# A change to a kernel

A Trainium2 kernel in Tile for eight cores. Each change is traced through the code before it is run; then its result is given, and at the end why.

## The inputs

From the reference program:

~~~python
kernel_name = 'mk_seq_preln_d2_jaxref_r8_156705'
~~~

The reference program's inputs, by name, type and shape, before any split over the cores:

~~~text
L0_attn_x: bfloat16 [2, 512, 512]
L0_attn_Wq: bfloat16 [512, 512]
L0_attn_Wk: bfloat16 [512, 128]
L0_attn_Wv: bfloat16 [512, 128]
L0_attn_Wo: bfloat16 [512, 512]
L0_ffn_w1q: bfloat16 [1376, 128]
L0_ffn_a1: bfloat16 [2, 512]
L0_ffn_b1: bfloat16 [1376, 2]
L0_ffn_w3q: bfloat16 [1376, 128]
L0_ffn_a3: bfloat16 [2, 512]
L0_ffn_b3: bfloat16 [1376, 2]
L0_ffn_w2q: bfloat16 [512, 344]
L0_ffn_a2: bfloat16 [2, 1376]
L0_ffn_b2: bfloat16 [512, 2]
L1_attn_wq: bfloat16 [512, 4096]
L1_attn_wk: bfloat16 [512, 1024]
L1_attn_wv: bfloat16 [512, 1024]
L1_attn_wo: bfloat16 [4096, 512]
L1_ffn_w_gate_up: bfloat16 [2752, 512]
L1_ffn_w_down: bfloat16 [512, 1376]
~~~

## The kernel

This version passes the check below.

~~~python
import numpy as np
import ml_dtypes
import concourse.bass as bass
from concourse import mybir
A = mybir.AluOpType
AF = mybir.ActivationFunctionType
BF = mybir.dt.bfloat16
F32 = mybir.dt.float32
NPBF = ml_dtypes.bfloat16
ALL8 = ("core_a", "core_b", "hbm")
GROUPS = [list(range(8))]
NEG = -1.0e30
EPS = 1e-5
KO = [0, 512, 896, 1152]
def input_shard_spec():
    return {
        "L0_attn_x": ("core_a", None, None),
        "L1_attn_wq": (None, ALL8),
        "L1_attn_wk": (None, ALL8),
        "L1_attn_wv": (None, ALL8),
        "L1_ffn_w_gate_up": (ALL8, None),
        "L1_ffn_w_down": (ALL8, None),
    }
def _tables():
    t = np.arange(512, dtype=np.float32)
    inv0 = (1.0 / 500000.0 ** (np.arange(0, 16, 2, dtype=np.float32) / 16)).astype(np.float32)
    f0 = t[:, None] * inv0[None, :]
    c0, s0 = np.cos(f0), np.sin(f0)
    rope0 = np.concatenate([c0, c0, s0, -s0], axis=1).astype(np.float32)
    HD = 128
    inv = 1.0 / 500000.0 ** (np.arange(0, HD, 2, dtype=np.float64) / HD)
    wl = 2.0 * np.pi / inv
    smooth = (1024 / wl - 1.0) / (4.0 - 1.0)
    sc = np.where(wl > 1024.0, inv / 8.0, inv)
    mid = (wl <= 1024.0) & (wl >= 256.0)
    sc = np.where(mid, (1 - smooth) * inv / 8.0 + smooth * inv, sc).astype(np.float32)
    f1 = sc[:, None] * t[None, :]
    cos1 = np.concatenate([np.cos(f1), np.cos(f1)], axis=0)
    sin1 = np.concatenate([np.sin(f1), -np.sin(f1)], axis=0)
    own = np.zeros((8, 128, 32), np.float32)
    msk = np.zeros((8, 128, 128), np.float32)
    for c in range(8):
        j = c % 4
        for i in range(4):
            for r in range(32):
                own[c, i * 32 + r] = rope0[i * 128 + 32 * j + r]
        for r in range(32):
            row = np.where(np.arange(128) > 32 * j + r, NEG, 0.0)
            for h in range(4):
                msk[c, h * 32 + r] = row
    mask1 = np.where(np.arange(128)[None, :] > np.arange(128)[:, None], NEG, 0.0)
    return dict(
        rope0=rope0,
        own=own.reshape(1024, 32),
        msk=msk.reshape(1024, 128).astype(NPBF),
        cs1=np.stack([cos1, sin1], axis=1).reshape(128, 1024).astype(NPBF),
        cst=np.concatenate([np.eye(128), np.kron(np.ones((4, 4)), np.eye(32)), mask1], axis=1).astype(NPBF),
    )
def kernel(tc, ins, outs):
    nc = tc.nc
    out = outs[0]
    T = _tables()
    d_rope0 = nc.inline_tensor(T["rope0"], name="rope0_tab")
    d_own = nc.inline_tensor(T["own"], name="own_tab")
    d_msk = nc.inline_tensor(T["msk"], name="msk_tab")
    d_cs1 = nc.inline_tensor(T["cs1"], name="cs1_tab")
    d_cst = nc.inline_tensor(T["cst"], name="cst_tab")
    x = ins["L0_attn_x"]
    from contextlib import ExitStack
    with ExitStack() as es:
        es.enter_context(nc.allow_low_precision(reason="bf16 operands, fp32 accumulation"))
        es.enter_context(nc.allow_non_contiguous_dma(reason="tiny lora factors"))
        P = es.enter_context(tc.sbuf_pool(name="persist", bufs=1))
        W = es.enter_context(tc.sbuf_pool(name="work", bufs=2))
        psA = es.enter_context(tc.psum_pool(name="psA", bufs=3))
        psB = es.enter_context(tc.psum_pool(name="psB", bufs=2))
        psC = es.enter_context(tc.psum_pool(name="psC", bufs=2))
        psP = es.enter_context(tc.psum_pool(name="psP", bufs=1))
        def pA():
            return psA.tile([128, 512], F32, name="pA")
        def pB():
            return psB.tile([128, 512], F32, name="pB")
        def pC():
            return psC.tile([128, 512], F32, name="pC")
        def pCb():
            return psC.tile([128, 1024], BF, name="pC")
        def pP():
            return psP.tile([128, 512], F32, name="pP")
        def pPb():
            return psP.tile([128, 1024], BF, name="pP")
        pid = nc.partition_id()
        offj = (pid % 4) * 32
        xb = P.tile([128, 4, 512], BF, name="xb", tag="e0")
        xo = P.tile([128, 512], BF, name="xo")
        cst = P.tile([128, 384], BF, name="cst")
        ident, A32, mask1 = cst[:, 0:128], cst[:, 128:256], cst[:, 256:384]
        for i in range(4):
            eng = nc.sync if i % 2 == 0 else nc.scalar
            eng.dma_start(out=xb[:, i, :], in_=x[0, i * 128 : (i + 1) * 128, :])
        nc.scalar.dma_start(out=cst[:], in_=d_cst[:])
        wkv = P.tile([128, 4, 256], BF, name="wkv")
        nc.sync.dma_start(out=wkv[:, :, 0:128], in_=ins["L0_attn_Wk"].rearrange("(c p) d -> p c d", p=128))
        nc.scalar.dma_start(out=wkv[:, :, 128:256], in_=ins["L0_attn_Wv"].rearrange("(c p) d -> p c d", p=128))
        rope0 = P.tile([128, 4, 32], F32, name="rope0")
        nc.sync.dma_start(out=rope0[:], in_=d_rope0.rearrange("(i p) f -> p i f", p=128))
        wq0 = P.tile([128, 4, 512], BF, name="wq0", tag="e2")
        nc.sync.dma_start(out=wq0[:], in_=ins["L0_attn_Wq"].rearrange("(c p) d -> p c d", p=128))
        ropeo = P.tile([128, 32], F32, name="ropeo")
        nc.gpsimd.dma_start(out=ropeo[:], in_=d_own[bass.ds(pid * 128, 128), :])
        mt0 = P.tile([128, 512], BF, name="mt0")
        maskB = mt0[:, 384:512]
        nc.gpsimd.dma_start(out=maskB, in_=d_msk[bass.ds(pid * 128, 128), :])
        wgu_s = P.tile([128, 3, 512], BF, name="wgu_s", tag="k3")
        wgu = ins["L1_ffn_w_gate_up"]
        nc.sync.dma_start(out=wgu_s[:, 0:2, :], in_=wgu[0:256, :].rearrange("(t p) d -> p t d", p=128))
        nc.sync.dma_start(out=wgu_s[0:88, 2, :], in_=wgu[256:344, :])
        wd_s = P.tile([64, 1376], BF, name="wd_s", tag="k4")
        nc.sync.dma_start(out=wd_s[:], in_=ins["L1_ffn_w_down"][:, :])
        w13 = P.tile([128, 2, 11, 128], BF, name="w13", tag="e5")
        for g, nm in enumerate(("L0_ffn_w1q", "L0_ffn_w3q")):
            nc.sync.dma_start(out=w13[:, g, 0:10, :], in_=ins[nm][0:1280, :].rearrange("(t p) d -> p t d", p=128))
            nc.sync.dma_start(out=w13[0:96, g, 10, :], in_=ins[nm][1280:1376, :])
        w2s = P.tile([128, 4, 344], BF, name="w2s")
        nc.sync.dma_start(out=w2s[:], in_=ins["L0_ffn_w2q"].rearrange("(t p) f -> p t f", p=128))
        wo0 = P.tile([128, 4, 512], BF, name="wo0", tag="e3")
        wo0v = ins["L0_attn_Wo"].rearrange("(k h d) n -> k h d n", k=8, h=4)
        for k in range(8):
            nc.sync.dma_start(out=wo0[16 * k : 16 * k + 16, :, :], in_=wo0v[k].rearrange("h d n -> d h n"))
        a13 = P.tile([4, 512], BF, name="a13")
        b13 = P.tile([4, 2, 1376], BF, name="b13", tag="e4")
        nc.gpsimd.memset(b13[:], 0.0)
        for g, (na, nb) in enumerate((("L0_ffn_a1", "L0_ffn_b1"), ("L0_ffn_a3", "L0_ffn_b3"))):
            nc.sync.dma_start(out=a13[2 * g : 2 * g + 2, :], in_=ins[na][:, :])
            nc.sync.dma_start(out=b13[2 * g : 2 * g + 2, g, :], in_=ins[nb].rearrange("f c -> c f"))
        a2s = P.tile([2, 1376], BF, name="a2s")
        b2t = P.tile([2, 512], BF, name="b2t")
        nc.sync.dma_start(out=a2s[:], in_=ins["L0_ffn_a2"][:, :])
        nc.sync.dma_start(out=b2t[:], in_=ins["L0_ffn_b2"].rearrange("f c -> c f"))
        wq1 = P.tile([128, 4, 512], BF, name="wq1")
        nc.sync.dma_start(out=wq1[:], in_=ins["L1_attn_wq"].rearrange("(c p) d -> p c d", p=128))
        wkv1 = P.tile([128, 4, 256], BF, name="wkv1")
        nc.sync.dma_start(out=wkv1[:, :, 0:128], in_=ins["L1_attn_wk"].rearrange("(c p) d -> p c d", p=128))
        nc.sync.dma_start(out=wkv1[:, :, 128:256], in_=ins["L1_attn_wv"].rearrange("(c p) d -> p c d", p=128))
        cs1 = P.tile([128, 2, 512], BF, name="cs1")
        nc.sync.dma_start(out=cs1[:], in_=d_cs1.rearrange("p (c t) -> p c t", c=2))
        wo1t = P.tile([128, 32, 512], BF, name="wo1t")
        wov = ins["L1_attn_wo"].rearrange("(h p) n -> p h n", p=128)
        def wo1(hd):
            return wo1t[:, hd, :]
        half = P.tile([128, 4], F32, name="half")
        nc.vector.memset(half[:], -0.5)
        Kp = P.tile([128, 4, 8, 32], BF, name="Kp", tag="k0")
        nc.vector.memset(Kp[:], 0.0)
        nc.vector.memset(Kp[:, :, :, 16:17], -1.0)
        Qp = P.tile([128, 2, 4, 4, 32], BF, name="Qp", tag="k1")
        nc.vector.memset(Qp[:], 0.0)
        mp = P.tile([128, 2, 4, 128], BF, name="mp", tag="k2")
        nc.gpsimd.memset(mp[:], 0.0)
        Va = P.tile([128, 4, 8, 17], BF, name="Va")
        nc.gpsimd.memset(Va[:, :, :, 16:17], 1.0)
        nc.gpsimd.memset(mt0[:, 0:384], 0.0)
        mt1 = P.tile([128, 512], BF, name="mt1")
        Va1 = P.tile([128, 2, 4, 128], BF, name="Va1")
        def layernorm(src, dst):
            st = W.tile([128, 6], F32, name="st", bufs=4)
            mv = W.tile([128, 2], F32, name="mv", bufs=4)
            rs = W.tile([128, 1], F32, name="rs", bufs=4)
            nc.vector.bn_stats(out=st[:], in_=src)
            nc.vector.bn_aggr(out=mv[:], in_=st[:])
            nc.vector.tensor_scalar(rs[:], mv[:, 1:2], EPS, None, op0=A.add)
            nc.gpsimd.tensor_tensor(rs[:], rs[:], half[:, 0:1], op=A.pow)
            nc.vector.tensor_scalar(dst, src, mv[:, 0:1], rs[:], op0=A.subtract, op1=A.mult)
        def transpose4(src, dst, eng):
            pt = pCb()
            for c in range(4):
                nc.tensor.transpose(pt[:, c * 128 : (c + 1) * 128], src[:, c * 128 : (c + 1) * 128], ident)
            pv = pt[:, 0:512].rearrange("p (c t) -> p c t", c=4)
            if eng == "v":
                nc.vector.tensor_copy(dst, pv)
            else:
                nc.scalar.copy(dst, pv)
        xT = P.tile([128, 4, 512], BF, name="xT", tag="e1")
        xoT = P.tile([128, 4, 128], BF, name="xoT")
        KT = [P.tile([128, 512], BF, name=f"KT{g}") for g in range(2)]
        QT = [P.tile([128, 4, 4, 32], BF, name=f"QT{g}") for g in range(2)]
        QTa = [P.tile([128, 4, 4, 32], BF, name=f"QTa{g}") for g in range(2)]
        mv0 = P.tile([128, 4, 2], F32, name="mv0")
        rs0 = P.tile([128, 4], F32, name="rs0")
        for i2 in range(2):
            for i in (2 * i2, 2 * i2 + 1):
                st = W.tile([128, 6], F32, name="st", bufs=4)
                nc.vector.bn_stats(out=st[:], in_=xb[:, i, :])
                nc.vector.bn_aggr(out=mv0[:, i, :], in_=st[:])
            i = 2 * i2
            nc.vector.tensor_scalar(rs0[:, i : i + 2], mv0[:, i : i + 2, 1], EPS, None, op0=A.add)
            nc.gpsimd.tensor_tensor(rs0[:, i : i + 2], rs0[:, i : i + 2], half[:, 0:2], op=A.pow)
        for i2 in range(2):
            kv = pA()
            for ii in range(2):
                i = 2 * i2 + ii
                xn = W.tile([128, 512], BF, name="xn", tag="xn", bufs=3)
                nc.vector.tensor_scalar(xn[:], xb[:, i, :], mv0[:, i, 0:1], rs0[:, i : i + 1], op0=A.subtract, op1=A.mult)
                transpose4(xn, xT[:, :, i * 128 : (i + 1) * 128], "s")
                for c in range(4):
                    nc.tensor.matmul(kv[:, ii * 256 : ii * 256 + 256], lhsT=xT[:, c, i * 128 : (i + 1) * 128], rhs=wkv[:, c, :], start=(c == 0), stop=(c == 3))
            kvv = kv[:].rearrange("p (i v k d) -> p i v k d", i=2, v=2, k=8)
            t1 = W.tile([128, 512], F32, name="rt1", tag="f32", bufs=4)
            t2 = W.tile([128, 512], F32, name="rt2", tag="f32", bufs=4)
            t1v = t1[:, 0:256].rearrange("p (i k d) -> p i k d", i=2, k=8)
            t2v = t2[:, 0:256].rearrange("p (i k d) -> p i k d", i=2, k=8)
            tab = rope0[:, 2 * i2 : 2 * i2 + 2, :]
            nc.vector.tensor_tensor(t1v, kvv[:, :, 0], tab[:, :, 0:16].unsqueeze(2).to_broadcast([128, 2, 8, 16]), op=A.mult)
            nc.vector.tensor_tensor(t2v, kvv[:, :, 0], tab[:, :, 16:32].unsqueeze(2).to_broadcast([128, 2, 8, 16]), op=A.mult)
            kd = Kp[:, 2 * i2 : 2 * i2 + 2]
            nc.vector.tensor_tensor(kd[..., 0:8], t1v[..., 0:8], t2v[..., 8:16], op=A.add)
            nc.vector.tensor_tensor(kd[..., 8:16], t1v[..., 8:16], t2v[..., 0:8], op=A.add)
            nc.scalar.copy(Va[:, 2 * i2 : 2 * i2 + 2, :, 0:16], kvv[:, :, 1])
        jv = nc.vector.snap((nc.vector.partition_id() % 4) * 32)
        for c in range(4):
            nc.vector.tensor_copy(
                xoT[:, c, :].rearrange("p (i r) -> p i r", i=4),
                xT[:, c, :].rearrange("p (i t) -> p i t", i=4)[:, :, bass.ds(jv, 32)],
            )
        qps = pA()
        for c in range(4):
            nc.tensor.matmul(qps[:], lhsT=xoT[:, c, :], rhs=wq0[:, c, :], start=(c == 0), stop=(c == 3))
        qv = qps[:].rearrange("p (n d) -> p n d", n=32)
        t1 = W.tile([128, 512], F32, name="rt1", tag="f32", bufs=4)
        t2 = W.tile([128, 512], F32, name="rt2", tag="f32", bufs=4)
        t1v = t1[:].rearrange("p (n d) -> p n d", n=32)
        t2v = t2[:].rearrange("p (n d) -> p n d", n=32)
        nc.vector.tensor_tensor(t1v, qv, ropeo[:, 0:16].unsqueeze(1).to_broadcast([128, 32, 16]), op=A.mult)
        nc.vector.tensor_tensor(t2v, qv, ropeo[:, 16:32].unsqueeze(1).to_broadcast([128, 32, 16]), op=A.mult)
        for g in range(2):
            qd = Qp[:, g].rearrange("p h s d -> p s h d")
            w1 = t1v[:, 16 * g : 16 * g + 16, :].rearrange("p (s h) d -> p s h d", h=4)
            w2 = t2v[:, 16 * g : 16 * g + 16, :].rearrange("p (s h) d -> p s h d", h=4)
            nc.vector.tensor_tensor(qd[..., 0:8], w1[..., 0:8], w2[..., 8:16], op=A.add)
            nc.vector.tensor_tensor(qd[..., 8:16], w1[..., 8:16], w2[..., 0:8], op=A.add)
        for i in range(4):
            nc.gpsimd.dma_start(out=xo[32 * i : 32 * i + 32, :], in_=x[0, bass.ds(offj + i * 128, 32), :])
        nc.gpsimd.memset(mt1[:, 0:384], 0.0)
        nc.gpsimd.tensor_copy(mt1[:, 384:512], mask1)
        for g in range(2):
            pt = pCb()
            for i in range(4):
                nc.tensor.transpose(pt[:, i * 128 : (i + 1) * 128], Kp[:, i, 4 * g : 4 * g + 4, :], ident)
            nc.scalar.copy(KT[g][:], pt[:, 0:512])
            pq = pCb()
            for h in range(4):
                nc.tensor.transpose(pq[:, h * 128 : (h + 1) * 128], Qp[:, g, h, :, :], ident)
            nc.vector.tensor_copy(
                QT[g][:].rearrange("p i h r -> p h i r"),
                pq[:, 0:512].rearrange("p (h i r) -> p h i r", h=4, i=4),
            )
        def gather(dst, src, pattern):
            with tc.collective(replica_groups=GROUPS, shared_outs=[dst], sems=1) as cc:
                (recv,) = cc.sems
                n = cc.remote_dma_broadcast_einops(dst, src, remote_sem=recv, repeat=pattern)
                cc.wait_inc(recv, n, acquire=[dst])
        cn = P.tile([128, 4, 8, 16], BF, name="cn")
        for g in range(2):
            for i in range(4):
                N = (i + 1) * 128
                for s in range(4):
                    sp = pA()
                    nc.tensor.matmul(sp[:, 0:N], lhsT=QT[g][32 * s : 32 * s + 32, i, :, :], rhs=KT[g][32 * s : 32 * s + 32, 0:N], start=True, stop=True)
                    scr = W.tile([128, 512], BF, name="scr")
                    nc.vector.tensor_tensor_reduce(
                        out=scr[:, 0:N], in0=sp[:, 0:N], in1=mt0[:, 512 - N : 512], scale=1.0, scalar=-3.0e38,
                        op0=A.add, op1=A.max, accum_out=mp[:, g, i, 32 * s + 16 : 32 * s + 17],
                    )
            pm = pCb()
            for i in range(4):
                nc.tensor.transpose(pm[:, i * 128 : (i + 1) * 128], mp[:, g, i, :], ident)
            nc.vector.tensor_tensor(
                QTa[g][:].rearrange("p i h r -> p (i h r)"), QT[g][:].rearrange("p i h r -> p (i h r)"), pm[:, 0:512], op=A.add
            )
        pre1 = P.tile([128, 4, 344], BF, name="pre1")
        for c2 in range(2):
            pw = pPb()
            for cc in range(2):
                c = c2 * 2 + cc
                for t, M in enumerate((128, 128, 88)):
                    o = cc * 344 + t * 128
                    nc.tensor.transpose(pw[:, o : o + M], wgu_s[0:M, t, c * 128 : (c + 1) * 128], ident[0:M, 0:M])
            nc.scalar.copy(pre1[:, 2 * c2 : 2 * c2 + 2, :], pw[:, 0:688].rearrange("p (c f) -> p c f", c=2))
        pre1d = P.tile([128, 11, 64], BF, name="pre1d")
        nc.gpsimd.memset(pre1d[:, 10, :], 0.0)
        pw = pPb()
        for it in range(11):
            M = min(128, 1376 - it * 128)
            nc.tensor.transpose(pw[0:M, it * 64 : it * 64 + 64], wd_s[:, it * 128 : it * 128 + M], ident[0:64, 0:64])
        nc.scalar.mul(pre1d[:, 0:10, :], pw[:, 0:640].rearrange("p (c f) -> p c f", f=64), 0.5)
        nc.scalar.mul(pre1d[0:96, 10, :], pw[0:96, 640:704], 0.5)
        Wgu1 = P.tile([128, 4, 2752], BF, name="Wgu1")
        Wd1 = P.tile([128, 11, 512], BF, name="Wd1")
        with tc.collective(replica_groups=GROUPS, shared_outs=[Wgu1[:], Wd1[:]], sems=2) as cc:
            r1, r2 = cc.sems
            n1 = cc.remote_dma_broadcast_einops(Wgu1[:], pre1[:], remote_sem=r1, repeat="R p c f -> S p c (R f)")
            n2 = cc.remote_dma_broadcast_einops(Wd1[:], pre1d[:], remote_sem=r2, repeat="R p c f -> S p c (R f)")
            cc.wait_inc(r1, n1, acquire=[Wgu1[:]])
            cc.wait_inc(r2, n2, acquire=[Wd1[:]])
        w1T = P.tile([128, 2, 1376], BF, name="w1T")
        for g in range(2):
            for lo, hi in ((0, 8), (8, 11)):
                pw = pPb()
                for it in range(lo, hi):
                    M = min(128, 1376 - it * 128)
                    nc.tensor.transpose(pw[:, (it - lo) * 128 : (it - lo) * 128 + M], w13[0:M, g, it, :], ident[0:M, 0:M])
                n = min(hi * 128, 1376) - lo * 128
                nc.scalar.copy(w1T[:, g, lo * 128 : lo * 128 + n], pw[:, 0:n])
        w2T = P.tile([128, 3, 512], BF, name="w2T")
        pw = pPb()
        for t in range(2):
            for k in range(4):
                nc.tensor.transpose(pw[:, t * 512 + k * 128 : t * 512 + k * 128 + 128], w2s[:, k, t * 128 : t * 128 + 128], ident)
        nc.scalar.mul(w2T[:, 0:2, :], pw[:].rearrange("p (t n) -> p t n", t=2), 0.5)
        pw = pPb()
        for k in range(4):
            nc.tensor.transpose(pw[0:88, k * 128 : k * 128 + 128], w2s[:, k, 256:344], ident)
        for c in range(4):
            nc.tensor.transpose(pw[:, 512 + 4 * c : 516 + 4 * c], a13[:, c * 128 : c * 128 + 128], ident[0:4, 0:4])
        for q in range(4):
            for t, M in enumerate((128, 128, 88)):
                o = 528 + (q * 3 + t) * 2
                nc.tensor.transpose(pw[0:M, o : o + 2], a2s[:, q * 344 + t * 128 : q * 344 + t * 128 + M], ident[0:2, 0:2])
        nc.scalar.mul(w2T[0:88, 2, :], pw[0:88, 0:512], 0.5)
        aT = P.tile([128, 4, 4], BF, name="aT")
        nc.vector.tensor_copy(aT[:], pw[:, 512:528].rearrange("p (c f) -> p c f", c=4))
        a2T = P.tile([128, 4, 3, 2], BF, name="a2T")
        a2v = pw[:, 528:552].rearrange("p (q t f) -> p q t f", q=4, t=3)
        nc.vector.tensor_copy(a2T[:, :, 0:2, :], a2v[:, :, 0:2, :])
        nc.vector.tensor_copy(a2T[0:88, :, 2, :], a2v[0:88, :, 2, :])
        nc.sync.dma_start(out=wo1t[:, 0:16, :], in_=wov[:, 0:16, :])
        nc.sync.dma_start(out=wo1t[:, 16:32, :], in_=wov[:, 16:32, :])
        for g in range(2):
            PTs = []
            for s in range(4):
                PT = W.tile([128, 1280], BF, name="PT0", tag="PT", bufs=4)
                PTs.append(PT)
            for kt in range(4):
                N = 512 - 128 * kt
                for s in range(4):
                    st = pB()
                    nc.tensor.matmul(st[:, 0:N], lhsT=KT[g][32 * s : 32 * s + 32, kt * 128 : (kt + 1) * 128],
                                     rhs=QTa[g][32 * s : 32 * s + 32, kt:4, :, :], start=True, stop=False)
                    nc.tensor.matmul(st[:, 0:128], lhsT=mt0[32 * s : 32 * s + 32, 384:512], rhs=A32[32 * s : 32 * s + 32, :], start=False, stop=True)
                    nc.scalar.activation(PTs[s][:, KO[kt] : KO[kt] + N], st[:, 0:N], AF.Exp, scale=0.25)
            cp = pC()
            for s in range(4):
                for i in range(4):
                    o = (s * 4 + i) * 17
                    for kt in range(i + 1):
                        nc.tensor.matmul(cp[:, o : o + 17], lhsT=PTs[s][:, KO[kt] + (i - kt) * 128 : KO[kt] + (i - kt + 1) * 128],
                                         rhs=Va[:, kt, 4 * g + s, :], start=(kt == 0), stop=(kt == i))
            cpv = cp[:, 0:272].rearrange("p (s i d) -> p s i d", s=4, i=4)
            rec = W.tile([128, 4, 4, 1], F32, name="rec0")
            nc.vector.reciprocal(rec[:], cpv[:, :, :, 16:17])
            for s in range(4):
                nc.vector.tensor_tensor(cn[:, :, 4 * g + s, :], cpv[:, s, :, 0:16], rec[:, s, :, :].to_broadcast([128, 4, 16]), op=A.mult)
        pt = pCb()
        for i in range(4):
            nc.tensor.transpose(pt[:, i * 128 : (i + 1) * 128], cn[:, i, :, :], ident)
        cT = P.tile([128, 4, 4, 32], BF, name="cT")
        nc.vector.tensor_copy(cT[:].rearrange("p h i r -> p i h r"), pt[:, 0:512].rearrange("p (i h r) -> p i h r", i=4, h=4))
        op = pC()
        for h in range(4):
            nc.tensor.matmul(op[:], lhsT=cT[:, h, :, :], rhs=wo0[:, h, :], start=(h == 0), stop=(h == 3))
        x1 = P.tile([128, 512], F32, name="x1")
        nc.vector.tensor_tensor(x1[:], op[:], xo[:], op=A.add)
        def ffn(xin, xout, Wg, Wu, Wd, tag):
            xn = W.tile([128, 512], BF, name="xn", tag="xn", bufs=3)
            layernorm(xin, xn[:])
            xnT = W.tile([128, 4, 128], BF, name="fxT")
            transpose4(xn, xnT[:], "v")
            hT = P.tile([128, 11, 128], BF, name="hT", tag="k4")
            for b0 in range(0, 11, 4):
                tiles = list(range(b0, min(b0 + 4, 11)))
                gp, up = pA(), pB()
                for it in tiles:
                    M = min(128, 1376 - it * 128)
                    o = (it - b0) * 128
                    for (ps, Wm) in ((gp, Wg), (up, Wu)):
                        for c in range(4):
                            nc.tensor.matmul(ps[0:M, o : o + 128], lhsT=Wm[:, c, it * 128 : it * 128 + M], rhs=xnT[:, c, :], start=(c == 0), stop=(c == 3))
                full = [it for it in tiles if it < 10]
                parts = [(128, 0, len(full) * 128, b0)]
                if 10 in tiles:
                    parts.append((96, len(full) * 128, len(full) * 128 + 128, 10))
                for (M, lo, hi, it0) in parts:
                    th = W.tile([128, 512], F32, name="th", tag="f32", bufs=4)
                    nc.scalar.activation(th[0:M, lo:hi], gp[0:M, lo:hi], AF.Tanh, scale=0.5)
                    tg = W.tile([128, 512], F32, name="tg", tag="f32", bufs=4)
                    nc.vector.scalar_tensor_tensor(tg[0:M, lo:hi], th[0:M, lo:hi], 1.0, gp[0:M, lo:hi], op0=A.add, op1=A.mult)
                    hv = hT[0:M, it0 : it0 + (hi - lo) // 128, :].rearrange("p a t -> p (a t)")
                    nc.vector.tensor_tensor(hv, tg[0:M, lo:hi], up[0:M, lo:hi], op=A.mult)
            yp = pC()
            for it in range(11):
                M = min(128, 1376 - it * 128)
                nc.tensor.matmul(yp[:], lhsT=hT[0:M, it, :], rhs=Wd[0:M, it, :], start=(it == 0), stop=(it == 10))
            nc.vector.tensor_tensor(xout, yp[:], xin, op=A.add)
        x2 = P.tile([128, 512], F32, name="x2", tag="k2")
        xn = W.tile([128, 512], BF, name="xn", tag="xn", bufs=3)
        layernorm(x1[:], xn[:])
        pt = pCb()
        for c in range(4):
            nc.tensor.transpose(pt[:, c * 128 : (c + 1) * 128], xn[:, c * 128 : (c + 1) * 128], ident)
        xnT = W.tile([128, 4, 128], BF, name="fxT")
        nc.vector.tensor_copy(xnT[:], pt[:, 0:512].rearrange("p (c t) -> p c t", c=4))
        px = pC()
        for c in range(4):
            nc.tensor.matmul(px[:, 0:128], lhsT=xn[:, c * 128 : (c + 1) * 128], rhs=ident, start=(c == 0), stop=(c == 3))
        xsT = P.tile([128, 128], BF, name="xsT")
        nc.scalar.copy(xsT[:], px[:, 0:128])
        pu = pC()
        for c in range(4):
            nc.tensor.matmul(pu[0:4, 0:128], lhsT=aT[:, c, :], rhs=xnT[:, c, :], start=(c == 0), stop=(c == 3))
        u4 = P.tile([4, 128], BF, name="u4")
        nc.scalar.mul(u4[:], pu[0:4, 0:128], 0.5)
        h0 = P.tile([128, 3, 4, 128], BF, name="h0", tag="k3")
        hs = P.tile([128, 3, 128], BF, name="hs")
        for t, M in enumerate((128, 128, 88)):
            gp, up = pA(), pB()
            for q in range(4):
                o = q * 344 + t * 128
                for g, ps in ((0, gp), (1, up)):
                    nc.tensor.matmul(ps[0:M, q * 128 : q * 128 + 128], lhsT=w1T[:, g, o : o + M], rhs=xsT[:], start=True, stop=False)
                    nc.tensor.matmul(ps[0:M, q * 128 : q * 128 + 128], lhsT=b13[:, g, o : o + M], rhs=u4[:], start=False, stop=True)
            th = W.tile([128, 512], F32, name="th", tag="f32", bufs=4)
            nc.scalar.activation(th[0:M, :], gp[0:M, :], AF.Tanh, scale=0.5)
            tg = W.tile([128, 512], F32, name="tg", tag="f32", bufs=4)
            nc.vector.scalar_tensor_tensor(tg[0:M, :], th[0:M, :], 1.0, gp[0:M, :], op0=A.add, op1=A.mult)
            nc.vector.tensor_tensor(h0[0:M, t].rearrange("p q n -> p (q n)"), tg[0:M, :], up[0:M, :], op=A.mult)
            ht = W.tile([128, 2, 128], BF, name="ht")
            nc.vector.tensor_tensor(ht[0:M], h0[0:M, t, 0:2, :], h0[0:M, t, 2:4, :], op=A.add)
            nc.vector.tensor_tensor(hs[0:M, t, :], ht[0:M, 0, :], ht[0:M, 1, :], op=A.add)
        pu = pC()
        for t, M in enumerate((128, 128, 88)):
            for q in range(4):
                nc.tensor.matmul(pu[0:2, 0:128], lhsT=a2T[0:M, q, t, :], rhs=h0[0:M, t, q, :], start=(t == 0 and q == 0), stop=(t == 2 and q == 3))
        u2 = P.tile([2, 128], BF, name="u2")
        nc.scalar.mul(u2[:], pu[0:2, 0:128], 0.25)
        yp = pC()
        for t, M in enumerate((128, 128, 88)):
            nc.tensor.matmul(yp[:], lhsT=hs[0:M, t, :], rhs=w2T[0:M, t, :], start=(t == 0), stop=False)
        nc.tensor.matmul(yp[:], lhsT=u2[:], rhs=b2t[:], start=False, stop=True)
        nc.vector.tensor_tensor(x2[:], yp[:], x1[:], op=A.add)
        xn = W.tile([128, 512], BF, name="xn", tag="xn", bufs=3)
        layernorm(x2[:], xn[:])
        xs = P.tile([128, 4, 128], BF, name="xs")
        transpose4(xn, xs[:], "v")
        xg = P.tile([128, 16, 8, 32], BF, name="xg", tag="xgfin")
        xsv = xs[:].rearrange("p c (i r) -> p (c i) r", r=32)
        with tc.collective(replica_groups=GROUPS, shared_outs=[xg[:]], sems=1) as cc:
            n = cc.remote_dma_broadcast_einops(xg[:, 0:8], xsv[:, 0:8], remote_sem=cc.sems[0], repeat="R p f r -> S p f R r")
            n += cc.remote_dma_broadcast_einops(xg[:, 8:16], xsv[:, 8:16], remote_sem=cc.sems[0], repeat="R p f r -> S p f R r")
            cc.wait_inc(cc.sems[0], n, acquire=[xg[:]])
        KT1 = P.tile([128, 2, 512], BF, name="KT1", tag="k0")
        QT1t = [P.tile([128, 2, 2, 512], BF, name=f"QT1_{q}", tag=f"e{1 + q}") for q in range(2)]
        QT1 = [QT1t[h // 2][:, h % 2] for h in range(4)]
        def xview(b, c):
            return xg[:, 4 * c : 4 * c + 4, 4 * b : 4 * b + 4, :]
        def proj_rope(wsl, b, dst):
            ps = pA()
            for c in range(4):
                nc.tensor.matmul(ps[:], lhsT=wsl(c), rhs=xview(b, c), start=(c == 0), stop=(c == 3))
            qb = W.tile([128, 512], BF, name="qb", bufs=3)
            nc.scalar.copy(qb[:], ps[:])
            t1 = W.tile([128, 512], BF, name="qt1", bufs=3)
            t2 = W.tile([128, 512], BF, name="qt2", bufs=3)
            nc.gpsimd.tensor_tensor(t1[:], qb[:], cs1[:, 0, :], op=A.mult)
            nc.vector.tensor_tensor(t2[0:64, :], qb[64:128, :], cs1[64:128, 1, :], op=A.mult)
            nc.vector.tensor_tensor(t2[64:128, :], qb[0:64, :], cs1[0:64, 1, :], op=A.mult)
            nc.vector.tensor_tensor(dst, t1[:], t2[:], op=A.add)
        sendt = [P.tile([128, 2, 8, 128], BF, name="send01", tag="e0"), P.tile([128, 2, 8, 128], BF, name="send23", tag="e4")]
        recvt = [P.tile([128, 2, 8, 128], BF, name="recv01", tag="e3"), P.tile([128, 2, 8, 128], BF, name="recv23", tag="e5")]
        send = [sendt[h // 2][:, h % 2] for h in range(4)]
        recv = [recvt[h // 2][:, h % 2] for h in range(4)]
        SC1 = float(1.0 / np.sqrt(128.0))
        for b in range(2):
            proj_rope(lambda c: wkv1[:, c, 0:128], b, KT1[:, b, :])
            vp = pB()
            for i in range(4):
                for c in range(4):
                    nc.tensor.matmul(vp[:, i * 128 : (i + 1) * 128], lhsT=xg[:, 4 * c + i, 4 * b : 4 * b + 4, :].rearrange("p R r -> p (R r)"), rhs=wkv1[:, c, 128:256], start=(c == 0), stop=(c == 3))
            nc.scalar.copy(Va1[:, b], vp[:].rearrange("p (i d) -> p i d", i=4))
        for h in range(4):
            for b in range(2):
                proj_rope(lambda c: wq1[:, c, h * 128 : (h + 1) * 128], b, QT1[h][:, b, :])
        wop = pP()
        def wo_part(h):
            for c in range(8):
                nc.tensor.matmul(wop[:], lhsT=recv[h][:, c, :], rhs=wo1(4 * c + h), start=(h == 0 and c == 0), stop=(h == 3 and c == 7))
        with tc.collective(replica_groups=GROUPS, shared_outs=recv, sems=4) as cc:
            for h in range(4):
                for b in range(2):
                    nm = W.tile([128, 4], F32, name="nm", bufs=3)
                    ls = W.tile([128, 4], F32, name="ls", bufs=3)
                    PT = W.tile([128, 4, 512], BF, name="PT1", tag="PT", bufs=4)
                    for qt in range(4):
                        N = (qt + 1) * 128
                        sp = pA()
                        nc.tensor.matmul(sp[:, 0:N], lhsT=QT1[h][:, b, qt * 128 : (qt + 1) * 128], rhs=KT1[:, b, 0:N], start=True, stop=True)
                        sm = W.tile([128, 512], F32, name="sm", tag="f32", bufs=4)
                        nc.vector.tensor_tensor_reduce(
                            out=sm[:, 0:N], in0=sp[:, 0:N], in1=mt1[:, 512 - N : 512], scale=-SC1, scalar=3.0e38,
                            op0=A.add, op1=A.min, accum_out=nm[:, qt : qt + 1],
                        )
                        pe = W.tile([128, 512], BF, name="pe", tag="xn", bufs=3)
                        nc.scalar.activation(pe[:, 0:N], sm[:, 0:N], AF.Exp, scale=-1.0, bias=nm[:, qt : qt + 1], accum_out=ls[:, qt : qt + 1])
                        nc.vector.reciprocal(ls[:, qt : qt + 1], ls[:, qt : qt + 1])
                        dg = W.tile([128, 128], BF, name="dg", bufs=3)
                        nc.gpsimd.tensor_scalar(dg[:], ident, ls[:, qt : qt + 1], None, op0=A.mult)
                        pt = pB()
                        for kt in range(qt + 1):
                            nc.tensor.matmul(pt[:, kt * 128 : kt * 128 + 128], lhsT=pe[:, kt * 128 : kt * 128 + 128], rhs=dg[:], start=True, stop=True)
                        dst = PT[:, 0 : qt + 1, qt * 128 : qt * 128 + 128]
                        src = pt[:, 0:N].rearrange("p (k q) -> p k q", q=128)
                        if qt < 3:
                            nc.vector.tensor_copy(dst, src)
                        else:
                            nc.scalar.copy(dst, src)
                    cp = pC()
                    for kt in range(4):
                        nc.tensor.matmul(cp[:, kt * 128 : 512], lhsT=Va1[:, b, kt, :], rhs=PT[:, kt, kt * 128 : 512], start=(kt == 0), stop=(kt == 3))
                    nc.scalar.copy(
                        send[h][:, 4 * b : 4 * b + 4, :].rearrange("p j (i r) -> p i j r", i=4),
                        cp[:].rearrange("p (i j r) -> p i j r", i=4, j=4),
                    )
                n = cc.remote_dma_broadcast_einops(recv[h], send[h], remote_sem=cc.sems[h], rearrange="R p S f -> S p R f")
                cc.wait_inc(cc.sems[h], n, acquire=[recv[h]])
                if h > 0:
                    wo_part(h - 1)
        wo_part(3)
        op = wop
        x3 = P.tile([128, 512], F32, name="x3", tag="k1")
        nc.vector.tensor_tensor(x3[:], op[:], x2[:], op=A.add)
        xf = P.tile([128, 512], BF, name="xf")
        ffn(x3[:], xf[:], Wgu1[:, :, 0:1376], Wgu1[:, :, 1376:2752], Wd1, "f1")
        fin = P.tile([128, 8, 512], BF, name="fin", tag="xgfin")
        gather(fin[:], xf[:], "R p f -> S p R f")
        outv = out[:, :, :].rearrange("b (i j r) d -> i r b j d", i=4, j=4)
        for i in range(4):
            for b in range(2):
                nc.sync.dma_start(out=outv[i, :, b], in_=fin[32 * i : 32 * i + 32, 4 * b : 4 * b + 4, :])
~~~

## The check

Each version is built for the chip and then run in the instruction-level simulator with its race detector on. The run must end, and the outputs must be finite and agree with the reference within bounds. A version can fail by a data race, a semaphore race, a deadlock, NaN or inf, wrong values, a read of memory that it has not written, or a refusal by the build. The simulator fills memory that was never written with NaN and refuses most reads of bytes that still belong to an earlier tile. Tile gives a tile its slot at its first write; tiles of one tag take their slots in the order in which the code first writes them, while other ready work may be reordered; a deadlock over slots is found when the kernel is built.

## Change 1, to the kernel above

~~~diff
--- before.py
+++ after.py
@@ -89,7 +89,6 @@
         def pPb():
             return psP.tile([128, 1024], BF, name="pP")
         pid = nc.partition_id()
-        offj = (pid % 4) * 32
         xb = P.tile([128, 4, 512], BF, name="xb", tag="e0")
         xo = P.tile([128, 512], BF, name="xo")
         cst = P.tile([128, 384], BF, name="cst")
@@ -122,20 +121,21 @@
             nc.sync.dma_start(out=w13[0:96, g, 10, :], in_=ins[nm][1280:1376, :])
         w2s = P.tile([128, 4, 344], BF, name="w2s")
         nc.sync.dma_start(out=w2s[:], in_=ins["L0_ffn_w2q"].rearrange("(t p) f -> p t f", p=128))
+        offs = nc.sync.snap((nc.sync.partition_id() % 4) * 32)
+        for i in range(4):
+            nc.sync.dma_start(out=xo[32 * i : 32 * i + 32, :], in_=x[0, bass.ds(offs + i * 128, 32), :])
         wo0 = P.tile([128, 4, 512], BF, name="wo0", tag="e3")
         wo0v = ins["L0_attn_Wo"].rearrange("(k h d) n -> k h d n", k=8, h=4)
         for k in range(8):
             nc.sync.dma_start(out=wo0[16 * k : 16 * k + 16, :, :], in_=wo0v[k].rearrange("h d n -> d h n"))
         a13 = P.tile([4, 512], BF, name="a13")
-        b13 = P.tile([4, 2, 1376], BF, name="b13", tag="e4")
-        nc.gpsimd.memset(b13[:], 0.0)
         for g, (na, nb) in enumerate((("L0_ffn_a1", "L0_ffn_b1"), ("L0_ffn_a3", "L0_ffn_b3"))):
             nc.sync.dma_start(out=a13[2 * g : 2 * g + 2, :], in_=ins[na][:, :])
-            nc.sync.dma_start(out=b13[2 * g : 2 * g + 2, g, :], in_=ins[nb].rearrange("f c -> c f"))
         a2s = P.tile([2, 1376], BF, name="a2s")
-        b2t = P.tile([2, 512], BF, name="b2t")
+        b2t = P.tile([128, 512], BF, name="b2t")
+        nc.vector.memset(b2t[:], 0.0)
         nc.sync.dma_start(out=a2s[:], in_=ins["L0_ffn_a2"][:, :])
-        nc.sync.dma_start(out=b2t[:], in_=ins["L0_ffn_b2"].rearrange("f c -> c f"))
+        nc.sync.dma_start(out=b2t[0:2, :], in_=ins["L0_ffn_b2"].rearrange("f c -> c f"))
         wq1 = P.tile([128, 4, 512], BF, name="wq1")
         nc.sync.dma_start(out=wq1[:], in_=ins["L1_attn_wq"].rearrange("(c p) d -> p c d", p=128))
         wkv1 = P.tile([128, 4, 256], BF, name="wkv1")
@@ -179,6 +179,13 @@
                 nc.vector.tensor_copy(dst, pv)
             else:
                 nc.scalar.copy(dst, pv)
+        def warm(n, lhsT, rhs):
+            wf = psP.tile([128, 512], F32, name="pP")
+            for _ in range(n):
+                nc.tensor.matmul(wf[:], lhsT=lhsT, rhs=rhs, start=True, stop=True)
+        zt = P.tile([128, 512], BF, name="zt", tag="k4")
+        nc.vector.memset(zt[:], 0.0)
+        warm(18, zt[:, 0:128], zt[:])
         xT = P.tile([128, 4, 512], BF, name="xT", tag="e1")
         xoT = P.tile([128, 4, 128], BF, name="xoT")
         KT = [P.tile([128, 512], BF, name=f"KT{g}") for g in range(2)]
@@ -198,7 +205,7 @@
             kv = pA()
             for ii in range(2):
                 i = 2 * i2 + ii
-                xn = W.tile([128, 512], BF, name="xn", tag="xn", bufs=3)
+                xn = W.tile([128, 512], BF, name="xn", tag="xn", bufs=5)
                 nc.vector.tensor_scalar(xn[:], xb[:, i, :], mv0[:, i, 0:1], rs0[:, i : i + 1], op0=A.subtract, op1=A.mult)
                 transpose4(xn, xT[:, :, i * 128 : (i + 1) * 128], "s")
                 for c in range(4):
@@ -212,8 +219,8 @@
             nc.vector.tensor_tensor(t1v, kvv[:, :, 0], tab[:, :, 0:16].unsqueeze(2).to_broadcast([128, 2, 8, 16]), op=A.mult)
             nc.vector.tensor_tensor(t2v, kvv[:, :, 0], tab[:, :, 16:32].unsqueeze(2).to_broadcast([128, 2, 8, 16]), op=A.mult)
             kd = Kp[:, 2 * i2 : 2 * i2 + 2]
-            nc.vector.tensor_tensor(kd[..., 0:8], t1v[..., 0:8], t2v[..., 8:16], op=A.add)
-            nc.vector.tensor_tensor(kd[..., 8:16], t1v[..., 8:16], t2v[..., 0:8], op=A.add)
+            nc.gpsimd.tensor_tensor(kd[..., 0:8], t1v[..., 0:8], t2v[..., 8:16], op=A.add)
+            nc.gpsimd.tensor_tensor(kd[..., 8:16], t1v[..., 8:16], t2v[..., 0:8], op=A.add)
             nc.scalar.copy(Va[:, 2 * i2 : 2 * i2 + 2, :, 0:16], kvv[:, :, 1])
         jv = nc.vector.snap((nc.vector.partition_id() % 4) * 32)
         for c in range(4):
@@ -237,8 +244,14 @@
             w2 = t2v[:, 16 * g : 16 * g + 16, :].rearrange("p (s h) d -> p s h d", h=4)
             nc.vector.tensor_tensor(qd[..., 0:8], w1[..., 0:8], w2[..., 8:16], op=A.add)
             nc.vector.tensor_tensor(qd[..., 8:16], w1[..., 8:16], w2[..., 0:8], op=A.add)
-        for i in range(4):
-            nc.gpsimd.dma_start(out=xo[32 * i : 32 * i + 32, :], in_=x[0, bass.ds(offj + i * 128, 32), :])
+        b13 = P.tile([128, 2, 1376], BF, name="b13", tag="e0")
+        nc.gpsimd.memset(b13[:], 0.0)
+        for g, nb in enumerate(("L0_ffn_b1", "L0_ffn_b3")):
+            nc.gpsimd.dma_start(out=b13[2 * g : 2 * g + 2, g, :], in_=ins[nb].rearrange("f c -> c f"))
+        u4 = P.tile([128, 128], BF, name="u4")
+        u2 = P.tile([128, 128], BF, name="u2")
+        nc.gpsimd.memset(u4[:], 0.0)
+        nc.gpsimd.memset(u2[:], 0.0)
         nc.gpsimd.memset(mt1[:, 0:384], 0.0)
         nc.gpsimd.tensor_copy(mt1[:, 384:512], mask1)
         for g in range(2):
@@ -342,7 +355,7 @@
             for kt in range(4):
                 N = 512 - 128 * kt
                 for s in range(4):
-                    st = pB()
+                    st = pA() if g == 1 and s % 2 == 0 else pB()
                     nc.tensor.matmul(st[:, 0:N], lhsT=KT[g][32 * s : 32 * s + 32, kt * 128 : (kt + 1) * 128],
                                      rhs=QTa[g][32 * s : 32 * s + 32, kt:4, :, :], start=True, stop=False)
                     nc.tensor.matmul(st[:, 0:128], lhsT=mt0[32 * s : 32 * s + 32, 384:512], rhs=A32[32 * s : 32 * s + 32, :], start=False, stop=True)
@@ -367,10 +380,11 @@
         op = pC()
         for h in range(4):
             nc.tensor.matmul(op[:], lhsT=cT[:, h, :, :], rhs=wo0[:, h, :], start=(h == 0), stop=(h == 3))
+        warm(7, wo0[:, 0, 0:128], cT[:])
         x1 = P.tile([128, 512], F32, name="x1")
         nc.vector.tensor_tensor(x1[:], op[:], xo[:], op=A.add)
         def ffn(xin, xout, Wg, Wu, Wd, tag):
-            xn = W.tile([128, 512], BF, name="xn", tag="xn", bufs=3)
+            xn = W.tile([128, 512], BF, name="xn", tag="xn", bufs=5)
             layernorm(xin, xn[:])
             xnT = W.tile([128, 4, 128], BF, name="fxT")
             transpose4(xn, xnT[:], "v")
@@ -401,7 +415,7 @@
                 nc.tensor.matmul(yp[:], lhsT=hT[0:M, it, :], rhs=Wd[0:M, it, :], start=(it == 0), stop=(it == 10))
             nc.vector.tensor_tensor(xout, yp[:], xin, op=A.add)
         x2 = P.tile([128, 512], F32, name="x2", tag="k2")
-        xn = W.tile([128, 512], BF, name="xn", tag="xn", bufs=3)
+        xn = W.tile([128, 512], BF, name="xn", tag="xn", bufs=5)
         layernorm(x1[:], xn[:])
         pt = pCb()
         for c in range(4):
@@ -416,8 +430,7 @@
         pu = pC()
         for c in range(4):
             nc.tensor.matmul(pu[0:4, 0:128], lhsT=aT[:, c, :], rhs=xnT[:, c, :], start=(c == 0), stop=(c == 3))
-        u4 = P.tile([4, 128], BF, name="u4")
-        nc.scalar.mul(u4[:], pu[0:4, 0:128], 0.5)
+        nc.scalar.mul(u4[0:4, :], pu[0:4, 0:128], 0.5)
         h0 = P.tile([128, 3, 4, 128], BF, name="h0", tag="k3")
         hs = P.tile([128, 3, 128], BF, name="hs")
         for t, M in enumerate((128, 128, 88)):
@@ -439,14 +452,13 @@
         for t, M in enumerate((128, 128, 88)):
             for q in range(4):
                 nc.tensor.matmul(pu[0:2, 0:128], lhsT=a2T[0:M, q, t, :], rhs=h0[0:M, t, q, :], start=(t == 0 and q == 0), stop=(t == 2 and q == 3))
-        u2 = P.tile([2, 128], BF, name="u2")
-        nc.scalar.mul(u2[:], pu[0:2, 0:128], 0.25)
+        nc.scalar.mul(u2[0:2, :], pu[0:2, 0:128], 0.25)
         yp = pC()
         for t, M in enumerate((128, 128, 88)):
             nc.tensor.matmul(yp[:], lhsT=hs[0:M, t, :], rhs=w2T[0:M, t, :], start=(t == 0), stop=False)
         nc.tensor.matmul(yp[:], lhsT=u2[:], rhs=b2t[:], start=False, stop=True)
         nc.vector.tensor_tensor(x2[:], yp[:], x1[:], op=A.add)
-        xn = W.tile([128, 512], BF, name="xn", tag="xn", bufs=3)
+        xn = W.tile([128, 512], BF, name="xn", tag="xn", bufs=5)
         layernorm(x2[:], xn[:])
         xs = P.tile([128, 4, 128], BF, name="xs")
         transpose4(xn, xs[:], "v")
@@ -485,14 +497,14 @@
                 for c in range(4):
                     nc.tensor.matmul(vp[:, i * 128 : (i + 1) * 128], lhsT=xg[:, 4 * c + i, 4 * b : 4 * b + 4, :].rearrange("p R r -> p (R r)"), rhs=wkv1[:, c, 128:256], start=(c == 0), stop=(c == 3))
             nc.scalar.copy(Va1[:, b], vp[:].rearrange("p (i d) -> p i d", i=4))
-        for h in range(4):
-            for b in range(2):
-                proj_rope(lambda c: wq1[:, c, h * 128 : (h + 1) * 128], b, QT1[h][:, b, :])
         wop = pP()
         def wo_part(h):
             for c in range(8):
                 nc.tensor.matmul(wop[:], lhsT=recv[h][:, c, :], rhs=wo1(4 * c + h), start=(h == 0 and c == 0), stop=(h == 3 and c == 7))
         with tc.collective(replica_groups=GROUPS, shared_outs=recv, sems=4) as cc:
+            for h in range(4):
+                for b in range(2):
+                    proj_rope(lambda c: wq1[:, c, h * 128 : (h + 1) * 128], b, QT1[h][:, b, :])
             for h in range(4):
                 for b in range(2):
                     nm = W.tile([128, 4], F32, name="nm", bufs=3)
@@ -507,26 +519,30 @@
                             out=sm[:, 0:N], in0=sp[:, 0:N], in1=mt1[:, 512 - N : 512], scale=-SC1, scalar=3.0e38,
                             op0=A.add, op1=A.min, accum_out=nm[:, qt : qt + 1],
                         )
-                        pe = W.tile([128, 512], BF, name="pe", tag="xn", bufs=3)
+                        pe = W.tile([128, 512], BF, name="pe", tag="xn", bufs=5)
                         nc.scalar.activation(pe[:, 0:N], sm[:, 0:N], AF.Exp, scale=-1.0, bias=nm[:, qt : qt + 1], accum_out=ls[:, qt : qt + 1])
-                        nc.vector.reciprocal(ls[:, qt : qt + 1], ls[:, qt : qt + 1])
-                        dg = W.tile([128, 128], BF, name="dg", bufs=3)
-                        nc.gpsimd.tensor_scalar(dg[:], ident, ls[:, qt : qt + 1], None, op0=A.mult)
-                        pt = pB()
+                        pt = psB.tile([128, 1024], BF, name="pB")
                         for kt in range(qt + 1):
-                            nc.tensor.matmul(pt[:, kt * 128 : kt * 128 + 128], lhsT=pe[:, kt * 128 : kt * 128 + 128], rhs=dg[:], start=True, stop=True)
+                            nc.tensor.transpose(pt[:, kt * 128 : kt * 128 + 128], pe[:, kt * 128 : kt * 128 + 128], ident)
                         dst = PT[:, 0 : qt + 1, qt * 128 : qt * 128 + 128]
                         src = pt[:, 0:N].rearrange("p (k q) -> p k q", q=128)
-                        if qt < 3:
+                        if qt < 2:
                             nc.vector.tensor_copy(dst, src)
                         else:
                             nc.scalar.copy(dst, src)
+                    rc = W.tile([128, 4], BF, name="rc")
+                    nc.vector.reciprocal(rc[:], ls[:])
+                    rb = pCb()
+                    for qt in range(4):
+                        nc.tensor.transpose(rb[:, qt * 128 : qt * 128 + 128], rc[:, qt : qt + 1].to_broadcast([128, 128]), ident)
                     cp = pC()
                     for kt in range(4):
                         nc.tensor.matmul(cp[:, kt * 128 : 512], lhsT=Va1[:, b, kt, :], rhs=PT[:, kt, kt * 128 : 512], start=(kt == 0), stop=(kt == 3))
-                    nc.scalar.copy(
+                    nc.vector.tensor_tensor(
                         send[h][:, 4 * b : 4 * b + 4, :].rearrange("p j (i r) -> p i j r", i=4),
                         cp[:].rearrange("p (i j r) -> p i j r", i=4, j=4),
+                        rb[:, 0:512].rearrange("p (i j r) -> p i j r", i=4, j=4),
+                        op=A.mult,
                     )
                 n = cc.remote_dma_broadcast_einops(recv[h], send[h], remote_sem=cc.sems[h], rearrange="R p S f -> S p R f")
                 cc.wait_inc(cc.sems[h], n, acquire=[recv[h]])
~~~

### Trace

1. The hunks in order.
- `offj` goes; `pid` stays for `ropeo` and `maskB`.
- The four `xo` loads move to the sync queue with `offs`; `b13` leaves tag `e4`; `b2t` grows to 128 partitions with a vector memset.
- New `warm`, which allocates `wf` in `psP` under name `pP`; new `zt` under tag `k4`, a memset, and `warm(18, ...)`.
- `xn` bufs goes from 3 to 5 (also in `ffn`, the x1/x2 norms and `pe`); the K rope adds move to gpsimd.
- `b13` becomes [128,2,1376] under `e0`; `u4` and `u2` become 128 rows, zeroed on gpsimd.
- Half of the `st` tiles for g=1 come from `pA`; `warm(7, ...)` follows the Wo matmuls.
- The `u4`/`u2` writes go to slices; the Q projections move inside the collective.
- `dg` goes; P is transposed unnormalised, and `rc`, `rb` and a vector multiply of `cp` by `rb` normalise at the end.

2. `xo` load. `offs` is (id % 4)*32, snapped on sync. Rows offs + i*128 to +32: the largest start is 96+384 = 480, ending at 512. Rows 0..127 of `xo` are all written, before `x1` reads them. `offj` has no other reader. This closes.

3. `b13`, `u4`, `u2`, `b2t`. Does any row of the 128-deep contraction hold unwritten bytes? `nc.gpsimd.memset(b13[:], 0.0)`, the two `u4`/`u2` memsets and the `b2t` memset cover all rows. The later writes cover rows 0..3, 0..1 and 0..1. Rows 0-1 of `b13` plane 0 hold b1, rows 2-3 of plane 1 hold b3, as before. The rest contribute 0*0. Closed by the memsets.

4. Tag `e0`: `xb`, then `b13`, then `send01`. The readers of `xb` are bn_stats and the four `tensor_scalar` calls, none of which needs `b13`. The readers of `b13` are the layer-0 FFN matmuls, and the first write of `send01` follows them. No loop. Sizes: `e0` goes from 4096 to 5504 bytes and `e4` from 5504 to 4096, so the pair is unchanged.

5. Tag `k4` in pool `P`, bufs=1. The users in code order are now:
- `wd_s`, first written by `nc.sync.dma_start(out=wd_s[:], ...)`;
- `zt`, first written by `nc.vector.memset(zt[:], 0.0)`;
- `hT`, in the final `ffn`.
With one slot, the memset of `zt` needs `wd_s` released, which needs every accessor of `wd_s` done. Its readers are the eleven `nc.tensor.transpose(pw[0:M, it * 64 : it * 64 + 64], wd_s[...], ident[0:64, 0:64])`, which stand after the first score pass. A late release alone would only delay the warm-up. The question is whether those transposes need anything that follows `zt`.

6. Pool `psP`, bufs=1. `warm` calls `psP.tile([128, 512], F32, name="pP")`, and `pPb` calls `psP.tile([128, 1024], BF, name="pP")`. The tag comes from the name, so they share one slot. First writes in code order: `wf` of warm(18), `pw` for c2=0, `pw` for c2=1, `pw` for `pre1d`, and so on. If the tag differed, PSUM would need 3+2+2+1+1 = 9 banks against 8, so sharing is the reading that fits.

7. The two tags together. The first `wf` is written by `nc.tensor.matmul(wf[:], lhsT=zt[:, 0:128], rhs=zt[:], ...)`, which needs the memset of `zt`.
- The memset waits for the `k4` slot, held by `wd_s`.
- `wd_s` is released only after the eleven transposes into the third `pw`.
- That `pw` is fourth in line for the single `pP` slot, behind `wf`.
- `wf` gives up its slot only after its 18 matmuls, which read `zt`.
The chain closes: `zt` → `wd_s` → `pw` → `wf` → `zt`. Could reordering break it? `zt` cannot take `k4` before `wd_s`, since `wd_s` is written earlier in the code; `pw` cannot take `pP` before `wf`. Both orders are fixed. Neither pool has a second buffer. The cycle is independent of core and timing.

8. `warm(7, wo0[:, 0, 0:128], cT[:])`. `cT` is 4*4*32 = 512 columns and `wo0` is loaded. This `wf` follows the last `pw` and precedes `wop` in `pP`; it depends on neither. No second cycle here.

9. K rope adds on gpsimd: `t1v` and `t2v` are SBUF tiles and `kd` is SBUF, so no PSUM operand reaches that engine. `st` from `pA` for g=1 at s=0,2 has the same shape, and the exponentials release it. Both close.

10. Q projections in the collective. They write `QT1` from `xg`, `wq1` and `cs1`, all produced earlier; no remote access is added. `recv` under `e3` and `e5` takes `wo0`'s and `w13`'s slots, whose readers precede it. Closes.

11. Softmax tail. `pt` and `pe` are both BF for the transpose; `rc` has four columns from `ls`, all written by `accum_out` for qt=0..3. `rb` and `cp` take the two `pC` slots. The multiply then reads `cp[:]` and `rb[:, 0:512]`, both in PSUM. The Trainium skill's PSUM page says a VectorE instruction may take at most one tensor input from PSUM, and that trn2 reads the second as zeros without an error. On that statement `send` would be zero and the outputs wrong. It lies behind the cycle of step 7 at scheduling; an operand check while the instruction is traced would come sooner, but the page names no such refusal.

12. Space. `xn` adds 2*1024 bytes; removing `dg` frees 768. Growth is small.

13. Ranking. The slot cycle through `k4` and `pP` is certain on every schedule and is met when the schedule is built. The two-PSUM-operand multiply is a second fault, later in effect, with a smaller chance of surfacing first as a refusal. The forecast is a deadlock found at the build.

Verdict before the run: it deadlocks (chance of passing: 3 in 100).

### Result

The version was refused by the build.

~~~text
AssertionError: tensor_tensor: in0 and in1 cannot both be in PSUM; an instruction reads at most one non-scalar input from PSUM (copy one to SBUF first)
~~~

## Trying a fix

Step 11 found this: in the refused `tensor_tensor`, `in0` is `cp` and `in1` is `rb`, both in PSUM. One of the two must pass through SBUF; here it is `rb`. The patch also cures step 7's cycle, which the refusal hid, by moving `zt` out of tag `k4`.

~~~diff
--- before.py
+++ after.py
@@ -184,5 +184,5 @@
             for _ in range(n):
                 nc.tensor.matmul(wf[:], lhsT=lhsT, rhs=rhs, start=True, stop=True)
-        zt = P.tile([128, 512], BF, name="zt", tag="k4")
+        zt = W.tile([128, 512], BF, name="zt", tag="scr")
         nc.vector.memset(zt[:], 0.0)
         warm(18, zt[:, 0:128], zt[:])
@@ -536,4 +536,6 @@
                     for qt in range(4):
                         nc.tensor.transpose(rb[:, qt * 128 : qt * 128 + 128], rc[:, qt : qt + 1].to_broadcast([128, 128]), ident)
+                    rbs = W.tile([128, 512], BF, name="rbs", tag="scr")
+                    nc.scalar.copy(rbs[:], rb[:, 0:512])
                     cp = pC()
                     for kt in range(4):
@@ -542,5 +544,5 @@
                         send[h][:, 4 * b : 4 * b + 4, :].rearrange("p j (i r) -> p i j r", i=4),
                         cp[:].rearrange("p (i j r) -> p i j r", i=4, j=4),
-                        rb[:, 0:512].rearrange("p (i j r) -> p i j r", i=4, j=4),
+                        rbs[:].rearrange("p (i j r) -> p i j r", i=4, j=4),
                         op=A.mult,
                     )
~~~

The multiply now has one PSUM operand. `zt` is the first user of `scr`, so the warm-up matmuls wait only for its memset and then release `pP`; `wd_s` no longer stands before them. Both tiles match the size of `scr`, so no SBUF is added. A count by hand leaves roughly 1 KiB per partition under 208 KiB, which makes space the main risk, followed by a refusal of the broadcast transpose. A pass is likely. Chance of passing: 82 in 100.

The patched version was refused by the build.

~~~text
ValueError: This dma_start needs 1377 read and 1377 write descriptors per DMA engine (2 in use): one per contiguous run of the last dimension, plus one for the semaphore. On the nc.gpsimd queue each engine's descriptor ring holds 1023 (dynamic_dma_scratch_size / 16 - 1). Split it into several dma_starts, or make the runs longer. It runs on the largest number of engines, up to 16, that divides the size of the outermost dimension of size > 1 in both out and in_ (their shapes follow, out first): a multiple of 16 in both uses them all. Too many descriptors (out, then in_) for APs b13_325 and L0_ffn_b1 with shapes [2, 1376, 1] and [2, 1376, 1]; aps [[2752, 2], [1, 1376], [1, 1]] and [[1, 2], [2, 1376], [1, 1]]
Generated at kernel.py:250
ant_traceback:   File "test.py", line 546, in test_kernel
_ret = kernel(tc, ins, outs)
[cut]
~~~

### A second try, on top of the first

The PSUM refusal is gone and another fault that it hid now shows; whether the slot cycle is cured, this message does not tell. Change 1 moved the `b13` loads from `nc.sync` to `nc.gpsimd`. Each load reads `rearrange("f c -> c f")`, so adjacent elements of the last dimension lie 2 apart in the source and each of the 1376 is a run of its own. The outermost size 2 puts one row on each of 2 engines: 1376 + 1 for the semaphore = 1377, against 1023 in the gpsimd ring. The repair chosen here is a queue that takes 1377. The sync queue allows 65,535 per engine and carried these same loads before; splitting would add DMAs for nothing. `L0_ffn_b3` has the same shape and is mended by the same line; `b2t` is on sync already.

~~~diff
--- before.py
+++ after.py
@@ -248,5 +248,5 @@
         nc.gpsimd.memset(b13[:], 0.0)
         for g, nb in enumerate(("L0_ffn_b1", "L0_ffn_b3")):
-            nc.gpsimd.dma_start(out=b13[2 * g : 2 * g + 2, g, :], in_=ins[nb].rearrange("f c -> c f"))
+            nc.sync.dma_start(out=b13[2 * g : 2 * g + 2, g, :], in_=ins[nb].rearrange("f c -> c f"))
         u4 = P.tile([128, 128], BF, name="u4")
         u2 = P.tile([128, 128], BF, name="u2")
~~~

Both loads leave the small ring, and 1377 is far below 65,535. On sync they wait for the gpsimd memset and so for the readers of `xb`, none of which needs a later sync DMA, so no loop arises. The remaining gpsimd DMAs move whole contiguous rows. What stays open is SBUF space, about 1 KiB per partition by hand count, and anything the build checks after this point. A pass is likely. Chance of passing: 86 in 100.

The patched version passed the check.

The run confirms the three mends together in the simulator, not on a chip; it does not prove the move of `zt` to `scr`, since no run showed the cycle. The patch cures both refusals. It gives up the gpsimd queue for the two `b13` loads and adds one ScalarE copy per head and batch, which the multiply must wait for.

## Why change 1 failed

A VectorE instruction takes at most one non-scalar input from PSUM: the message states it, and the Trainium skill's PSUM page gives the same limit. `rb` is a full 512-column stream and not a `[P, 1]` scalar. Before change 1 the division by the row sums went through `dg`, and one `nc.scalar.copy` read `cp` alone.

The second rule is one of ring size: a strided last dimension costs a descriptor per element, and the gpsimd ring holds far fewer than the sync queue takes. Before the change `nc.sync` issued those loads.

On a chip. The build refuses this version, so no program exists and nothing reaches a chip.

The trace in hindsight. Step 11 found the operands and quoted the rule, but took the effect to be wrong values, and step 13 ranked it behind the slot cycle. Step 11 had leaned towards dismissing a refusal because "the page names no such refusal", although the check counts a refusal by the build as a failure, and a test of operands needs only the arguments of one call. Slots are scheduled on leaving the context, after every call has been traced, so the operand fault comes first.

The descriptor fault was missed. Step 3 counted the rows of `b13` and asked whether they were written, but not how many runs the moved loads have. Its message came only once the multiply was mended, although the loads stand earlier in the code, so that test runs later than the operand test.

The cycle of steps 5 to 7 was never reported by a run. Its reasoning follows from the printed first-write order, and the patched version does not have it, since `zt` no longer shares a tag with `wd_s`.

Step 6 holds: separate tags for the `pP` tiles would need nine banks, and the one tag makes 3+2+2+1 = 8.

To carry over. When a change gives a VectorE instruction such as `tensor_tensor` two non-scalar inputs, trace both to their pools, and if both are PSUM tiles expect a refusal at the call. Rank such an operand check ahead of a slot deadlock, which is found only when the whole kernel is scheduled. When a DMA moves to the gpsimd queue, count its contiguous runs per engine, plus one for the semaphore, against the ring.
